# Graph convolution and five-step gated graph layer with residuals and normalisation

A Trainium2 kernel in raw Bass, and a series of changes to it. Each change is traced through the code, then its result is given.

The 128 graphs are handled as 32 quads of four, in eight groups of four quads; each group takes 20 steps, one per quad and layer of the gated recurrence. While group g goes through the recurrence, the same slots prepare the convolution layer of group g + 1 (`next_at`) and finish the normalisation and output of group g - 1 (`last_at`). `over_groups` lays out groups -1 to 8 for PE, ScalarE, VectorE and GpSimd, and SP keeps its own queue of loads and stores. PE makes the products and transposes in eight PSUM banks, ScalarE and VectorE evacuate and combine them with hi/lo splits, and GpSimd does part of the elementwise work. Order between engines, and much of the order within one, comes from counting semaphores, most with thresholds worked out from the step, quad or group index.

## The inputs

The reference program's inputs, by name, type and shape:

~~~text
x: float32 [128, 128, 128]
adj: float32 [128, 128, 128]
nodemask: float32 [128, 128]
L0_gnn_alpha: float32 [1]
L0_gnn_W: float32 [128, 128]
L0_gnn_b: float32 [128]
L1_gnn_weight: float32 [5, 128, 128]
L1_gnn_w_ih: float32 [384, 128]
L1_gnn_w_hh: float32 [384, 128]
L1_gnn_b_ih: float32 [384]
L1_gnn_b_hh: float32 [384]
~~~

## The kernel

This version passes the check below.

~~~python
from contextlib import ExitStack
import concourse.bass as bass
from concourse import mybir
P = 128
QUADS = 4
BATCH = 4
COLS = BATCH * P
MESSAGE_SCALE = 1024.0
EPS = 1e-5
F32 = mybir.dt.float32
F32R = mybir.dt.float32r
F16 = mybir.dt.float16
ALU = mybir.AluOpType
ACT = mybir.ActivationFunctionType
AX_X = mybir.AxisListType.X
def resnorm_graph_kernel(nc, x, adj, nodemask, alpha, w0, b0, weight, w_ih, w_hh, b_ih, b_hh, out):
    GRAPHS, NODES, FEATS = x.shape
    LAYERS = weight.shape[0]
    GATES = w_ih.shape[0] // FEATS
    assert NODES == P and FEATS == P and GRAPHS == P and GATES == 3
    NQ = GRAPHS // BATCH
    GROUPS = NQ // QUADS
    STEPS = LAYERS * QUADS
    assert GROUPS * QUADS == NQ and GROUPS % 2 == 0 and LAYERS == 5
    x_v = x.rearrange("(m b) n f -> m n b f", b=BATCH)
    adj_v = adj.rearrange("(m b) i j -> m i b j", b=BATCH)
    out_v = out.rearrange("(m b) n f -> m n b f", b=BATCH)
    with ExitStack() as ctx:
        def sb(name, shape, dt=F32):
            return ctx.enter_context(nc.sbuf_tensor(name, shape, dt))
        def sem(name):
            return ctx.enter_context(nc.semaphore(name))
        ident = sb("ident", [P, P])
        w_ih_in = sb("w_ih_in", [P, GATES, P])
        w_hh_in = sb("w_hh_in", [P, GATES, P])
        weight_in = sb("weight_in", [P, LAYERS, P])
        w0_in = sb("w0_in", [P, P])
        mask_in = sb("mask_in", [P, P])
        bias_in = sb("bias_in", [P, P])
        alpha_col = sb("alpha_col", [P, 1])
        b0_rows = sb("b0_rows", [P, P])
        w_ihT = sb("w_ihT", [P, GATES * P])
        weightT = sb("weightT", [P, LAYERS, P])
        miscT = sb("miscT", [P, 3, P])
        w0T, maskT, biasT = (miscT[:, i, :] for i in range(3))
        w_hh_hi = sb("w_hh_hi", [P, GATES * P], F32R)
        w_hh_lo = sb("w_hh_lo", [P, GATES * P], F32R)
        msg_hi = sb("msg_hi", [P, LAYERS, GATES * P], F32R)
        msg_lo = sb("msg_lo", [P, LAYERS, GATES * P], F32R)
        bias_rz = sb("bias_rz", [P, 2])
        eps_tile = sb("eps_tile", [P, BATCH])
        minus_half = sb("minus_half", [P, BATCH])
        adj_raw = sb("adj_raw", [P, QUADS, COLS])
        x_raw = sb("x_raw", [P, QUADS, COLS])
        deg_sum = sb("deg_sum", [P, BATCH])
        deg = sb("deg", [P, BATCH])
        d_inv = sb("d_inv", [P, QUADS, BATCH])
        xd = sb("xd", [P, 2, COLS])
        normT = sb("normT", [P, 2, COLS])
        convT = sb("convT", [P, COLS])
        y0 = sb("y0", [P, COLS])
        s0 = sb("s0", [P, QUADS, COLS])
        adj01 = sb("adj01", [P, 2, QUADS, COLS], F16)
        x1 = sb("x1", [P, 2, QUADS, COLS])
        stats0 = sb("stats0", [P, BATCH, 6])
        mv0 = sb("mv0", [P, QUADS, BATCH, 2])
        ve0 = sb("ve0", [P, QUADS, BATCH])
        rstd0 = sb("rstd0", [P, QUADS, BATCH])
        shift0 = sb("shift0", [P, QUADS, BATCH])
        h = sb("h", [P, QUADS, COLS])
        h_hi = sb("h_hi", [P, QUADS, COLS], F32R)
        h_lo = sb("h_lo", [P, QUADS, COLS], F32R)
        nat_hi = sb("nat_hi", [P, 2, COLS], F16)
        nat_lo = sb("nat_lo", [P, 2, COLS], F16)
        agg_hi = sb("agg_hi", [P, 2, COLS], F32R)
        agg_lo = sb("agg_lo", [P, 2, COLS], F32R)
        r_gate = sb("r_gate", [P, COLS])
        z_gate = sb("z_gate", [P, COLS])
        cand = sb("cand", [P, COLS])
        n_gate = sb("n_gate", [P, 2, COLS])
        diff = sb("diff", [P, COLS])
        w = sb("w", [P, QUADS, COLS])
        stats1 = sb("stats1", [P, BATCH, 6])
        mv1 = sb("mv1", [P, QUADS, BATCH, 2])
        ve1 = sb("ve1", [P, QUADS, BATCH])
        rstd1 = sb("rstd1", [P, QUADS, BATCH])
        shift1 = sb("shift1", [P, QUADS, BATCH])
        names = ("ps_t", "ps_agg", "ps_r", "ps_z", "ps_in", "ps_hn", "ps_a", "ps_b")
        ps_t, ps_agg, ps_r, ps_z, ps_in, ps_hn, ps_a, ps_b = (
            ctx.enter_context(nc.psum_tensor(name, [P, COLS], F32)) for name in names)
        bias_zeroed = sem("bias_zeroed")
        consts_set = sem("consts_set")
        ident_set = sem("ident_set")
        first_in = sem("first_in")
        scalars_in = sem("scalars_in")
        weights_in = sem("weights_in")
        misc_turned = sem("misc_turned")
        misc_set = sem("misc_set")
        biases_set = sem("biases_set")
        weights_turned = sem("weights_turned")
        turned_set = sem("turned_set")
        w_hh_hi_set = sem("w_hh_hi_set")
        w_hh_lo_set = sem("w_hh_lo_set")
        msg_mm = sem("msg_mm")
        msg_hi_set = sem("msg_hi_set")
        msg_lo_set = sem("msg_lo_set")
        adj_in = [sem(f"adj_in{q}") for q in range(QUADS)]
        x_in = [sem(f"x_in{q}") for q in range(QUADS)]
        deg_sum_done = sem("deg_sum_done")
        deg_done = sem("deg_done")
        adj01_done = sem("adj01_done")
        d_inv_done = sem("d_inv_done")
        xd_done = sem("xd_done")
        adjT_mm = sem("adjT_mm")
        normT_done = sem("normT_done")
        conv_mm = sem("conv_mm")
        convT_done = sem("convT_done")
        lin_mm = sem("lin_mm")
        y0_done = sem("y0_done")
        s0_done = sem("s0_done")
        mv0_done = sem("mv0_done")
        ve0_done = sem("ve0_done")
        rstd0_done = sem("rstd0_done")
        shift0_done = sem("shift0_done")
        x1_done = sem("x1_done")
        turn_mm = sem("turn_mm")
        nat_hi_done = sem("nat_hi_done")
        nat_lo_done = sem("nat_lo_done")
        agg_mm = sem("agg_mm")
        agg_hi_done = sem("agg_hi_done")
        agg_lo_done = sem("agg_lo_done")
        r_mm = sem("r_mm")
        hn_mm = sem("hn_mm")
        in_mm = sem("in_mm")
        z_mm = sem("z_mm")
        r_done = sem("r_done")
        z_done = sem("z_done")
        rh_done = sem("rh_done")
        cand_done = sem("cand_done")
        n_done = sem("n_done")
        diff_done = sem("diff_done")
        zdiff_done = sem("zdiff_done")
        h_done = sem("h_done")
        h_hi_done = sem("h_hi_done")
        h_lo_done = sem("h_lo_done")
        h0_done = sem("h0_done")
        last_turn_mm = sem("last_turn_mm")
        w_done = sem("w_done")
        mv1_done = sem("mv1_done")
        ve1_done = sem("ve1_done")
        rstd1_done = sem("rstd1_done")
        shift1_done = sem("shift1_done")
        out_done = sem("out_done")
        stored = [sem(f"stored{q}") for q in range(QUADS)]
        block = ctx.enter_context(nc.Block())
        def quad_cols(b):
            return slice(b * P, (b + 1) * P)
        def by_graph(ap):
            return ap.rearrange("p (b c) -> p b c", b=BATCH)
        def wait(engine, semaphore, count):
            if not isinstance(count, int) or count > 0:
                engine.wait_ge(semaphore, count)
        def over_groups(engine, group):
            group(-1, 1, False, False, True)
            group(0, 0, False, True, True)
            with engine.Fori(0, (GROUPS - 2) // 2) as i:
                group(2 * i + 1, 1, True, True, True)
                group(2 * i + 2, 0, True, True, True)
            group(GROUPS - 1, 1, True, True, False)
            group(GROUPS, 0, True, False, False)
        def there(s, before, here, after):
            return before if s < 0 else here if s < STEPS else after
        def quad_at(s, phase, pace):
            k, rest = divmod(s - phase, pace)
            return k if rest == 0 and 0 <= k < QUADS else None
        DEGREE, SCALE, SPREAD, LINEAR, RESIDUAL, STATS, RSTD, NORMED = range(8)
        FIRST_L0 = STEPS - QUADS - NORMED
        TURN_SLOT, MESSAGE_SLOT = FIRST_L0 + 3, FIRST_L0 + 6
        def next_at(s, phase, here):
            return quad_at(s, phase, QUADS) if here else quad_at(s, phase + FIRST_L0, 1)
        LAST_STATS, LAST_RSTD, LAST_NORMED = 2, 3, 4
        def last_at(s, phase, here):
            return quad_at(s, phase, QUADS) if here else quad_at(s, phase - LAST_STATS, 1)
        def adjT_bank(here):
            return ps_a if here else ps_in
        MSG_BANKS = (ps_z, ps_t, ps_r, ps_agg, ps_hn)
        def first_group(before, here):
            return not before and here
        def setup_slot(s, slot, before, here):
            return not before and not here and s == slot
        @block.sync
        def _(sp):
            def load(m, k):
                wait(sp, adjT_mm, m - QUADS + 1)
                wait(sp, adj01_done, m - QUADS + 1)
                sp.dma_start(by_graph(adj_raw[:, k, :]), adj_v[m]).then_inc(adj_in[k], 16)
                wait(sp, s0_done, m - QUADS + 1)
                sp.dma_start(by_graph(x_raw[:, k, :]), x_v[m]).then_inc(x_in[k], 16)
            def store(m, q):
                wait(sp, out_done, m + 1)
                sp.dma_start(out_v[m], by_graph(w[:, q, :])).then_inc(stored[q], 16)
            behind = 3 * QUADS - 1
            for m in range(behind):
                load(m, m % QUADS)
            rounds = (NQ - behind) // QUADS
            with sp.Fori(0, rounds) as i:
                for k in range(QUADS):
                    load(QUADS * i + behind + k, (behind + k) % QUADS)
                    store(QUADS * i + k, k)
            for m in range(behind + rounds * QUADS, NQ):
                load(m, m % QUADS)
                store(m - behind, (m - behind) % QUADS)
            for m in range(NQ - behind, NQ):
                store(m, m % QUADS)
            for q in range(QUADS):
                sp.wait_ge(stored[q], 16 * GROUPS)
        @block.tensor
        def _(pe):
            pe.wait_ge(ident_set, 2)
            pe.wait_ge(first_in, 16 * 4)
            for i, a in enumerate((w0_in, mask_in, bias_in)):
                last = nc.tensor.transpose(ps_z[:, quad_cols(i)], a[:], ident[:])
            last.then_inc(misc_turned, 1)
            def turn_weights():
                pe.wait_ge(weights_in, 16 * 3)
                turns = [(ps_r, g, w_ih_in[:, g, :]) for g in range(GATES)]
                turns += [(ps_hn, g, w_hh_in[:, g, :]) for g in range(GATES)]
                turns += [(ps_hn, GATES, weight_in[:, LAYERS - 1, :])]
                turns += [(ps_agg, l, weight_in[:, l, :]) for l in range(LAYERS - 1)]
                for bank, i, a in turns:
                    last = nc.tensor.transpose(bank[:, quad_cols(i)], a, ident[:])
                last.then_inc(weights_turned, 1)
            def message_weights():
                pe.wait_ge(misc_set, 1)
                pe.wait_ge(turned_set, 3)
                pe.wait_ge(w_hh_lo_set, 1)
                for l, bank in enumerate(MSG_BANKS):
                    nc.tensor.matmul(bank[:, 0:GATES * P], weightT[:, l, :], w_ihT[:], start=True, stop=True)\
                        .then_inc(msg_mm, 1)
            def product(bank, weights, moving, start, stop):
                (w_hi, w_lo), (m_hi, m_lo) = weights, moving
                nc.tensor.matmul(bank[:], w_lo, m_hi, start=start, stop=False)
                nc.tensor.matmul(bank[:], w_hi, m_lo, start=False, stop=False)
                return nc.tensor.matmul(bank[:], w_hi, m_hi, start=False, stop=stop)
            def group(g, par, before, here, after):
                for s in range(STEPS):
                    n = STEPS * g + s
                    q, l = s % QUADS, s // QUADS
                    s1, s2 = s + 1, s + 2
                    state = (h_hi[:, q, :], h_lo[:, q, :])
                    msgs = (agg_hi[:, s % 2, :], agg_lo[:, s % 2, :])
                    def w_state(gate):
                        return w_hh_hi[:, quad_cols(gate)], w_hh_lo[:, quad_cols(gate)]
                    def w_msgs(gate):
                        return msg_hi[:, l, quad_cols(gate)], msg_lo[:, l, quad_cols(gate)]
                    if setup_slot(s, TURN_SLOT, before, here):
                        turn_weights()
                    if setup_slot(s, MESSAGE_SLOT, before, here):
                        message_weights()
                    if here:
                        if first_group(before, here) and s == 0:
                            pe.wait_ge(msg_lo_set, LAYERS)
                        wait(pe, h_hi_done, n + 1)
                        wait(pe, h_lo_done, n + 1)
                        wait(pe, r_done, n)
                        product(ps_r, w_state(0), state, True, False)
                        wait(pe, agg_hi_done, n + 1)
                        wait(pe, agg_lo_done, n + 1)
                        product(ps_r, w_msgs(0), msgs, False, True).then_inc(r_mm, 1)
                    if here:
                        wait(pe, rh_done, n)
                        product(ps_hn, w_state(2), state, True, True).then_inc(hn_mm, 1)
                    if there(s1, before, here, after):
                        wait(pe, nat_hi_done, n + 2)
                        wait(pe, nat_lo_done, n + 2)
                        wait(pe, adj01_done, QUADS * (g + s1 // STEPS) + s1 % QUADS + 1)
                        wait(pe, agg_lo_done, n + 1)
                        for b in range(BATCH):
                            edges = adj01[:, (par + s1 // STEPS) % 2, s1 % QUADS, quad_cols(b)]
                            nc.tensor.matmul(ps_agg[:, quad_cols(b)], nat_lo[:, s1 % 2, quad_cols(b)], edges,
                                             start=True, stop=False)
                            last = nc.tensor.matmul(ps_agg[:, quad_cols(b)], nat_hi[:, s1 % 2, quad_cols(b)], edges,
                                                    start=False, stop=True)
                        last.then_inc(agg_mm, 1)
                    k = next_at(s, LINEAR, here)
                    if after and k is not None:
                        m = QUADS * (g + 1) + k
                        wait(pe, xd_done, m + 1)
                        wait(pe, normT_done, m + 1)
                        wait(pe, convT_done, m)
                        if before:
                            wait(pe, w_done, QUADS * g)
                        for b in range(BATCH):
                            last = nc.tensor.matmul(ps_b[:, quad_cols(b)], xd[:, k % 2, quad_cols(b)],
                                                    normT[:, k % 2, quad_cols(b)], start=True, stop=True)
                        last.then_inc(conv_mm, 1)
                    if here:
                        wait(pe, cand_done, n)
                        product(ps_in, w_msgs(2), msgs, True, True).then_inc(in_mm, 1)
                    q2, l2 = s2 % QUADS, s2 % STEPS // QUADS
                    g2 = g + s2 // STEPS
                    if l2 == 0 and (before if s2 < STEPS else here):
                        wait(pe, h_done, n + 2 - QUADS + 1)
                        wait(pe, w_done, QUADS * (g2 - 1) + q2)
                        wait(pe, convT_done, QUADS * (g2 + 1) if there(s2, before, here, after) else NQ)
                        for b in range(BATCH):
                            last = nc.tensor.transpose(ps_b[:, quad_cols(b)], h[:, q2, quad_cols(b)], ident[:])
                        last.then_inc(last_turn_mm, 1)
                    if there(s2, before, here, after):
                        if l2 == 0:
                            wait(pe, x1_done, QUADS * g2 + q2 + 1)
                        else:
                            wait(pe, h_done, n + 2 - QUADS + 1)
                        if s1 % STEPS // QUADS == 0:
                            wait(pe, h0_done, QUADS * (g + s1 // STEPS) + s1 % QUADS + 1)
                        else:
                            wait(pe, nat_lo_done, n + 2)
                        for b in range(BATCH):
                            a = x1[:, (par + s2 // STEPS) % 2, q2, quad_cols(b)] if l2 == 0 else h[:, q2, quad_cols(b)]
                            last = nc.tensor.transpose(ps_t[:, quad_cols(b)], a, ident[:])
                        last.then_inc(turn_mm, 1)
                    k = next_at(s, SCALE, here)
                    if after and k is not None:
                        m = QUADS * (g + 1) + k
                        pe.wait_ge(adj_in[k], 16 * (g + 2))
                        wait(pe, y0_done if here else normT_done, m)
                        for b in range(BATCH):
                            last = nc.tensor.transpose(adjT_bank(here)[:, quad_cols(b)], adj_raw[:, k, quad_cols(b)],
                                                       ident[:])
                        last.then_inc(adjT_mm, 1)
                    if here:
                        wait(pe, z_done, n)
                        product(ps_z, w_state(1), state, True, False)
                        product(ps_z, w_msgs(1), msgs, False, True).then_inc(z_mm, 1)
                    k = next_at(s, LINEAR, here)
                    if after and k is not None:
                        wait(pe, convT_done, QUADS * (g + 1) + k + 1)
                        wait(pe, y0_done, QUADS * (g + 1) + k)
                        if first_group(before, True) and k == 0:
                            pe.wait_ge(misc_set, 1)
                        for b in range(BATCH):
                            last = nc.tensor.matmul(ps_a[:, quad_cols(b)], convT[:, quad_cols(b)], w0T,
                                                    start=True, stop=True)
                        last.then_inc(lin_mm, 1)
            over_groups(pe, group)
        @block.scalar
        def _(act):
            act.dma_start(w0_in[:], w0).then_inc(first_in, 16)
            act.dma_start(mask_in[:], nodemask).then_inc(first_in, 16)
            act.wait_ge(bias_zeroed, 1)
            act.dma_start(bias_in[0:GATES, :], b_ih.rearrange("(g c) -> g c", g=GATES)).then_inc(first_in, 16)
            act.dma_start(bias_in[GATES:2 * GATES, :], b_hh.rearrange("(g c) -> g c", g=GATES)).then_inc(first_in, 16)
            act.dma_start(w_ih_in[:], w_ih.rearrange("(g c) e -> c g e", g=GATES)).then_inc(weights_in, 16)
            act.dma_start(weight_in[:], weight.rearrange("l d e -> d l e")).then_inc(weights_in, 16)
            act.dma_start(w_hh_in[:], w_hh.rearrange("(g c) e -> c g e", g=GATES)).then_inc(weights_in, 16)
            def turn_weights():
                act.wait_ge(weights_turned, 1)
                nc.scalar.activation(w_ihT[:], ps_r[:, 0:GATES * P], ACT.Copy).then_inc(turned_set, 1)
                nc.scalar.activation(w_hh_hi[:], ps_hn[:, 0:GATES * P], ACT.Copy).then_inc(w_hh_hi_set, 1)
                nc.scalar.activation(weightT[:, 0:LAYERS - 1, :].rearrange("p l d -> p (l d)"), ps_agg[:],
                                     ACT.Copy).then_inc(turned_set, 1)
                act.wait_ge(w_hh_lo_set, 1)
                nc.scalar.activation(weightT[:, LAYERS - 1, :], ps_hn[:, GATES * P:], ACT.Copy)\
                    .then_inc(turned_set, 1)
            def message_weights():
                for l, bank in enumerate(MSG_BANKS):
                    act.wait_ge(msg_mm, l + 1)
                    nc.scalar.activation(msg_hi[:, l, :], bank[:, 0:GATES * P], ACT.Copy,
                                         scale=1.0 / MESSAGE_SCALE).then_inc(msg_hi_set, 1)
            def group(g, par, before, here, after):
                for s in range(STEPS):
                    n = STEPS * g + s
                    s2, s1 = s + 2, s + 1
                    q2, l2 = s2 % QUADS, s2 % STEPS // QUADS
                    par2 = (par + s2 // STEPS) % 2
                    k0 = next_at(s, NORMED, here) if after else None
                    k1 = last_at(s, LAST_NORMED, here) if before else None
                    def normed(graphs):
                        last0 = last1 = None
                        for b in graphs:
                            if k0 is not None:
                                wait(act, shift0_done, QUADS * (g + 1) + k0 + 1)
                                last0 = nc.scalar.activation(
                                    x1[:, 1 - par, k0, quad_cols(b)], s0[:, k0, quad_cols(b)], ACT.Identity,
                                    bias=shift0[:, k0, b:b + 1], scale=rstd0[:, k0, b:b + 1])
                            if k1 is not None:
                                wait(act, shift1_done, QUADS * (g - 1) + k1 + 1)
                                last1 = nc.scalar.activation(
                                    w[:, k1, quad_cols(b)], w[:, k1, quad_cols(b)], ACT.Identity,
                                    bias=shift1[:, k1, b:b + 1], scale=rstd1[:, k1, b:b + 1])
                        return last0, last1
                    if setup_slot(s, TURN_SLOT, before, here):
                        turn_weights()
                    if setup_slot(s, MESSAGE_SLOT, before, here):
                        message_weights()
                    if first_group(before, here) and s == 0:
                        act.wait_ge(biases_set, 1)
                    if there(s - 1, before, here, after):
                        wait(act, z_mm, n)
                        wait(act, zdiff_done, n - 1)
                        nc.scalar.activation(z_gate[:], ps_z[:], ACT.Sigmoid, bias=bias_rz[:, 1:2]).then_inc(z_done, 1)
                    if there(s1, before, here, after):
                        if s1 % STEPS // QUADS == 0:
                            wait(act, h0_done, QUADS * (g + s1 // STEPS) + s1 % QUADS + 1)
                        else:
                            wait(act, h_done, n + 1 - QUADS + 1)
                        nc.scalar.activation(h_hi[:, s1 % QUADS, :], h[:, s1 % QUADS, :],
                                             ACT.Copy).then_inc(h_hi_done, 1)
                    if here:
                        wait(act, r_mm, n + 1)
                        wait(act, rh_done, n)
                        nc.scalar.activation(r_gate[:], ps_r[:], ACT.Sigmoid, bias=bias_rz[:, 0:1]).then_inc(r_done, 1)
                    if there(s1, before, here, after):
                        wait(act, agg_mm, n + 2)
                        wait(act, z_mm, n)
                        nc.scalar.activation(agg_hi[:, s1 % 2, :], ps_agg[:], ACT.Copy).then_inc(agg_hi_done, 1)
                    k = next_at(s, LINEAR, here)
                    if after and k is not None:
                        m = QUADS * (g + 1) + k
                        wait(act, conv_mm, m + 1)
                        wait(act, lin_mm, m)
                        nc.scalar.activation(convT[:], ps_b[:], ACT.Copy).then_inc(convT_done, 1)
                    normed(range(BATCH // 2))
                    if here:
                        wait(act, cand_done, n + 1)
                        wait(act, h_done, n - 1)
                        nc.scalar.activation(n_gate[:, s % 2, :], cand[:], ACT.Tanh,
                                             bias=biasT[:, 2:3]).then_inc(n_done, 1)
                    if there(s2, before, here, after):
                        wait(act, agg_mm, n + 1)
                        if l2 == 0:
                            wait(act, x1_done, QUADS * (g + s2 // STEPS) + q2 + 1)
                            nc.scalar.activation(nat_hi[:, s2 % 2, :], x1[:, par2, q2, :], ACT.Copy,
                                                 scale=MESSAGE_SCALE).then_inc(nat_hi_done, 1)
                            wait(act, turn_mm, n + 3)
                            wait(act, h_done, n + 2 - QUADS + 1)
                            nc.scalar.activation(h[:, q2, :], ps_t[:], ACT.Copy).then_inc(h0_done, 1)
                        else:
                            wait(act, turn_mm, n + 3)
                            nc.scalar.activation(nat_hi[:, s2 % 2, :], ps_t[:], ACT.Copy,
                                                 scale=MESSAGE_SCALE).then_inc(nat_hi_done, 1)
                    last0, last1 = normed(range(BATCH // 2, BATCH))
                    if k0 is not None:
                        last0.then_inc(x1_done, 1)
                    if k1 is not None:
                        last1.then_inc(out_done, 1)
            over_groups(act, group)
        @block.vector
        def _(dve):
            dve.wait_ge(misc_turned, 1)
            nc.vector.tensor_copy(miscT[:].rearrange("p i c -> p (i c)"), ps_z[:, 0:3 * P]).then_inc(misc_set, 1)
            dve.wait_ge(misc_set, 1)
            nc.vector.tensor_tensor(bias_rz[:], biasT[:, 0:2], biasT[:, GATES:GATES + 2], ALU.add)\
                .then_inc(biases_set, 1)
            dve.wait_ge(scalars_in, 16 * 2)
            def turn_weights():
                dve.wait_ge(w_hh_hi_set, 1)
                nc.vector.tensor_tensor(w_hh_lo[:], ps_hn[:, 0:GATES * P], w_hh_hi[:].bitcast(F32), ALU.subtract)\
                    .then_inc(w_hh_lo_set, 1)
            def message_weights():
                for l, bank in enumerate(MSG_BANKS):
                    dve.wait_ge(msg_hi_set, l + 1)
                    nc.vector.scalar_tensor_tensor(msg_lo[:, l, :], bank[:, 0:GATES * P], 1.0 / MESSAGE_SCALE,
                                                   msg_hi[:, l, :].bitcast(F32), ALU.mult, ALU.subtract)\
                        .then_inc(msg_lo_set, 1)
            def norm_stats(src, stats, mv, mv_sem):
                for b in range(BATCH):
                    nc.vector.bn_stats(stats[:, b, :], src[:, quad_cols(b)])
                dve.drain()
                for b in range(BATCH):
                    last = nc.vector.bn_aggr(mv[:, b, :], stats[:, b, :])
                last.then_inc(mv_sem, 1)
            def group(g, par, before, here, after):
                for s in range(STEPS):
                    n = STEPS * g + s
                    s2, s1 = s + 2, s + 1
                    q2, l2 = s2 % QUADS, s2 % STEPS // QUADS
                    g2 = g + s2 // STEPS
                    par2 = (par + s2 // STEPS) % 2
                    if setup_slot(s, TURN_SLOT, before, here):
                        turn_weights()
                    if setup_slot(s, MESSAGE_SLOT, before, here):
                        message_weights()
                    k = next_at(s, NORMED, here)
                    if after and k is not None:
                        wait(dve, rstd0_done, QUADS * (g + 1) + k + 1)
                        nc.vector.scalar_tensor_tensor(shift0[:, k, :], mv0[:, k, :, 0], -1.0,
                                                       rstd0[:, k, :], ALU.mult, ALU.mult)\
                            .then_inc(shift0_done, 1)
                    k = last_at(s, LAST_NORMED, here)
                    if before and k is not None:
                        wait(dve, rstd1_done, QUADS * (g - 1) + k + 1)
                        nc.vector.scalar_tensor_tensor(shift1[:, k, :], mv1[:, k, :, 0], -1.0,
                                                       rstd1[:, k, :], ALU.mult, ALU.mult)\
                            .then_inc(shift1_done, 1)
                    if here:
                        wait(dve, hn_mm, n + 1)
                        wait(dve, r_done, n + 1)
                        wait(dve, n_done, n)
                        nc.vector.scalar_tensor_tensor(cand[:], ps_hn[:], biasT[:, 5:6], r_gate[:], ALU.add, ALU.mult)\
                            .then_inc(rh_done, 1)
                        wait(dve, rh_done, n + 1)
                        wait(dve, in_mm, n + 1)
                        nc.vector.tensor_tensor(cand[:], ps_in[:], cand[:], ALU.add).then_inc(cand_done, 1)
                    if there(s1, before, here, after):
                        wait(dve, agg_hi_done, n + 2)
                        nc.vector.tensor_tensor(agg_lo[:, s1 % 2, :], ps_agg[:], agg_hi[:, s1 % 2, :].bitcast(F32),
                                                ALU.subtract).then_inc(agg_lo_done, 1)
                    if there(s - 1, before, here, after):
                        wait(dve, zdiff_done, n)
                        nc.vector.tensor_tensor(h[:, (s - 1) % QUADS, :], n_gate[:, (s - 1) % 2, :], diff[:],
                                                ALU.add).then_inc(h_done, 1)
                    if there(s2, before, here, after):
                        wait(dve, nat_hi_done, n + 3)
                        src = x1[:, par2, q2, :] if l2 == 0 else ps_t[:]
                        nc.vector.scalar_tensor_tensor(nat_lo[:, s2 % 2, :], src, MESSAGE_SCALE, nat_hi[:, s2 % 2, :],
                                                       ALU.mult, ALU.subtract).then_inc(nat_lo_done, 1)
                    if l2 == 0 and (before if s2 < STEPS else here):
                        m = QUADS * (g2 - 1) + q2
                        wait(dve, last_turn_mm, m + 1)
                        if before and s2 >= STEPS:
                            for q in [0] if q2 == 0 else range(1, QUADS):
                                dve.wait_ge(stored[q], 16 * g)
                        for b in range(BATCH):
                            last = nc.vector.scalar_tensor_tensor(
                                w[:, q2, quad_cols(b)], ps_b[:, quad_cols(b)], maskT[:, bass.ds(BATCH * m + b, 1)],
                                x1[:, 1 - par2, q2, quad_cols(b)], ALU.mult, ALU.add)
                        last.then_inc(w_done, 1)
                    def residual(k):
                        m = QUADS * (g + 1) + k
                        wait(dve, s0_done, m)
                        wait(dve, lin_mm, m + 1)
                        for b in range(BATCH):
                            last = nc.vector.scalar_tensor_tensor(y0[:, quad_cols(b)], ps_a[:, quad_cols(b)],
                                                                  d_inv[:, k, b:b + 1], b0_rows[:], ALU.mult, ALU.add)
                        last.then_inc(y0_done, 1)
                        wait(dve, y0_done, m + 1)
                        dve.wait_ge(x_in[k], 16 * (g + 2))
                        wait(dve, x1_done, m - QUADS + 1)
                        nc.vector.scalar_tensor_tensor(s0[:, k, :], y0[:], 0.0, x_raw[:, k, :], ALU.max, ALU.add)\
                            .then_inc(s0_done, 1)
                    def scale(k):
                        m = QUADS * (g + 1) + k
                        wait(dve, adjT_mm, m + 1)
                        wait(dve, conv_mm, m - 1)
                        nc.vector.scalar_tensor_tensor(
                            by_graph(normT[:, k % 2, :]), by_graph(adjT_bank(here)[:]), alpha_col[:],
                            ident[:].unsqueeze(1).to_broadcast([P, BATCH, P]), ALU.mult, ALU.add)\
                            .then_inc(normT_done, 1)
                    def statistics(k):
                        wait(dve, s0_done, QUADS * (g + 1) + k + 1)
                        wait(dve, mv0_done, QUADS * (g + 1) + k)
                        norm_stats(s0[:, k, :], stats0, mv0[:, k, :, :], mv0_done)
                    def degree(k):
                        m = QUADS * (g + 1) + k
                        dve.wait_ge(adj_in[k], 16 * (g + 2))
                        wait(dve, deg_done, m)
                        nc.vector.reduce_sum(deg_sum[:], by_graph(adj_raw[:, k, :]), axis=AX_X)\
                            .then_inc(deg_sum_done, 1)
                        wait(dve, d_inv_done, m)
                        wait(dve, deg_sum_done, m + 1)
                        nc.vector.tensor_scalar(deg[:], deg_sum[:], alpha_col[:], 1.0, ALU.mult, ALU.add)\
                            .then_inc(deg_done, 1)
                    def pattern(k):
                        wait(dve, agg_mm, STEPS * g)
                        nc.vector.tensor_scalar(adj01[:, 1 - par, k, :], adj_raw[:, k, :], 0.0, None,
                                                ALU.not_equal).then_inc(adj01_done, 1)
                    pieces = [(RESIDUAL, residual), (SCALE, scale), (STATS, statistics), (DEGREE, degree),
                              (SPREAD, pattern)]
                    if after:
                        for phase, piece in pieces:
                            k = next_at(s, phase, here)
                            if k is not None:
                                piece(k)
                    k = last_at(s, LAST_STATS, here)
                    if before and k is not None:
                        if k > 0:
                            dve.wait_ge(mv1_done, QUADS * (g - 1) + k)
                        norm_stats(w[:, k, :], stats1, mv1[:, k, :, :], mv1_done)
            over_groups(dve, group)
        @block.gpsimd
        def _(pool):
            nc.gpsimd.memset(bias_in[:], 0.0).then_inc(bias_zeroed, 1)
            nc.gpsimd.memset(ident[:], 0.0).then_inc(ident_set, 1)
            pool.wait_ge(ident_set, 1)
            nc.gpsimd.affine_select(out=ident[:], in_=ident[:], compare_op=ALU.not_equal, fill=1.0, base=0,
                                    pattern=[[-1, P]], channel_multiplier=1).then_inc(ident_set, 1)
            pool.dma_start(alpha_col[:], alpha.rearrange("(a n) -> a n", a=1).to_broadcast([P, 1]))\
                .then_inc(scalars_in, 16)
            pool.dma_start(b0_rows[:], b0.rearrange("(a n) -> a n", a=1).to_broadcast([P, P])).then_inc(scalars_in, 16)
            nc.gpsimd.memset(eps_tile[:], EPS).then_inc(consts_set, 1)
            nc.gpsimd.memset(minus_half[:], -0.5).then_inc(consts_set, 1)
            pool.wait_ge(consts_set, 2)
            def norm_scale(mv, mv_sem, ve, ve_sem, rstd, rstd_sem, m, k):
                wait(pool, mv_sem, m + 1)
                nc.gpsimd.tensor_tensor(ve[:, k, :], mv[:, k, :, 1], eps_tile[:], ALU.add)\
                    .then_inc(ve_sem, 1)
                wait(pool, ve_sem, m + 1)
                nc.gpsimd.tensor_tensor(rstd[:, k, :], ve[:, k, :], minus_half[:], ALU.pow)\
                    .then_inc(rstd_sem, 1)
            def group(g, par, before, here, after):
                for s in range(STEPS):
                    n = STEPS * g + s
                    s1 = s + 1
                    if there(s - 1, before, here, after):
                        wait(pool, n_done, n)
                        wait(pool, h_done, n - 1)
                        nc.gpsimd.tensor_tensor(diff[:], h[:, (s - 1) % QUADS, :], n_gate[:, (s - 1) % 2, :],
                                                ALU.subtract).then_inc(diff_done, 1)
                        wait(pool, diff_done, n)
                        wait(pool, z_done, n)
                        nc.gpsimd.tensor_tensor(diff[:], diff[:], z_gate[:], ALU.mult).then_inc(zdiff_done, 1)
                    if there(s1, before, here, after):
                        wait(pool, h_hi_done, n + 2)
                        nc.gpsimd.tensor_tensor(h_lo[:, s1 % QUADS, :], h[:, s1 % QUADS, :], h_hi[:, s1 % QUADS, :].bitcast(F32),
                                                ALU.subtract).then_inc(h_lo_done, 1)
                    k = next_at(s, SPREAD, here)
                    if after and k is not None:
                        m = QUADS * (g + 1) + k
                        wait(pool, d_inv_done, m + 1)
                        pool.wait_ge(x_in[k], 16 * (g + 2))
                        wait(pool, conv_mm, m - 1)
                        nc.gpsimd.tensor_tensor(by_graph(xd[:, k % 2, :]), by_graph(x_raw[:, k, :]),
                                                d_inv[:, k, :].unsqueeze(2).to_broadcast([P, BATCH, P]),
                                                ALU.mult).then_inc(xd_done, 1)
                    k = next_at(s, SCALE, here)
                    if after and k is not None:
                        m = QUADS * (g + 1) + k
                        wait(pool, deg_done, m + 1)
                        wait(pool, y0_done, m - QUADS + 1)
                        nc.gpsimd.tensor_tensor(d_inv[:, k, :], deg[:], minus_half[:], ALU.pow).then_inc(d_inv_done, 1)
                    k = next_at(s, RSTD, here)
                    if after and k is not None:
                        m = QUADS * (g + 1) + k
                        wait(pool, x1_done, m - QUADS + 1)
                        norm_scale(mv0, mv0_done, ve0, ve0_done, rstd0, rstd0_done, m, k)
                    k = last_at(s, LAST_RSTD, here)
                    if before and k is not None:
                        m = QUADS * (g - 1) + k
                        norm_scale(mv1, mv1_done, ve1, ve1_done, rstd1, rstd1_done, m, k)
            over_groups(pool, group)
_INS = ["x", "adj", "nodemask", "L0_gnn_alpha", "L0_gnn_W", "L0_gnn_b", "L1_gnn_weight", "L1_gnn_w_ih",
        "L1_gnn_w_hh", "L1_gnn_b_ih", "L1_gnn_b_hh"]
def kernel(**inputs):
    import numpy as _np
    import concourse.bacc as _bacc
    from concourse import mybir as _mybir
    from concourse.bass_utils import run_bass_kernel_spmd as _run
    nc = _bacc.Bacc("TRN2", target_bir_lowering=False, num_devices=1)
    arrays, args = {}, []
    for name in _INS:
        a = _np.ascontiguousarray(inputs[name])
        arrays[f"in_{name}_dram"] = a
        args.append(nc.dram_tensor(f"in_{name}_dram", a.shape, _mybir.dt.from_np(a.dtype), kind="ExternalInput").ap())
    shape = inputs["x"].shape
    args.append(nc.dram_tensor("out_dram", shape, _mybir.dt.float32, kind="ExternalOutput").ap())
    resnorm_graph_kernel(nc, *args)
    r = _run(nc, [arrays], core_ids=[0])
    return r.results[0]["out_dram"]
~~~

## The check

Each version is built for the chip and then run in the instruction-level simulator with its race detector on. The run must end, and the outputs must be finite and agree with the reference within bounds. A version can fail by a data race (a PSUM bank conflict among them), a semaphore race, a deadlock, NaN or inf, wrong values, a read of memory that it has not written, or a refusal by the build. The simulator fills memory that was never written with NaN and refuses most reads of bytes that still belong to an earlier tile.

## Change 1, to the kernel above

~~~diff
--- before.py
+++ after.py
@@ -196,22 +196,25 @@
                 sp.dma_start(by_graph(adj_raw[:, k, :]), adj_v[m]).then_inc(adj_in[k], 16)
                 wait(sp, s0_done, m - QUADS + 1)
                 sp.dma_start(by_graph(x_raw[:, k, :]), x_v[m]).then_inc(x_in[k], 16)
-            def store(m, q):
-                wait(sp, out_done, m + 1)
-                sp.dma_start(out_v[m], by_graph(w[:, q, :])).then_inc(stored[q], 16)
-            behind = 3 * QUADS - 1
-            for m in range(behind):
-                load(m, m % QUADS)
-            rounds = (NQ - behind) // QUADS
-            with sp.Fori(0, rounds) as i:
-                for k in range(QUADS):
-                    load(QUADS * i + behind + k, (behind + k) % QUADS)
-                    store(QUADS * i + k, k)
-            for m in range(behind + rounds * QUADS, NQ):
-                load(m, m % QUADS)
-                store(m - behind, (m - behind) % QUADS)
-            for m in range(NQ - behind, NQ):
-                store(m, m % QUADS)
+            def group(g, par, before, here, after, more):
+                for s in range(STEPS):
+                    k = last_at(s, LAST_NORMED + 1, here)
+                    if before and k is not None:
+                        m = QUADS * (g - 1) + k
+                        wait(sp, out_done, m + 1)
+                        sp.dma_start(out_v[m], by_graph(w[:, k, :])).then_inc(stored[k], 16)
+                    k = next_at(s, RESIDUAL + 1, here)
+                    if more and k is not None:
+                        load(QUADS * (g + 2) + k, k)
+            for k in range(QUADS):
+                load(k, k)
+            group(-1, 1, False, False, True, True)
+            group(0, 0, False, True, True, True)
+            with sp.Fori(0, (GROUPS - 4) // 2) as i:
+                group(2 * i + 1, 1, True, True, True, True)
+                group(2 * i + 2, 0, True, True, True, True)
+            for g in range(GROUPS - 3, GROUPS + 1):
+                group(g, g % 2, True, g < GROUPS, g < GROUPS - 1, g < GROUPS - 2)
             for q in range(QUADS):
                 sp.wait_ge(stored[q], 16 * GROUPS)
         @block.tensor
~~~

On `nc.sync`, the lag-based load and store loops become a `group` schedule placing each store at `last_at(s, LAST_NORMED + 1, here)` and each load after the first four at `next_at(s, RESIDUAL + 1, here)`. Two things are to be checked: whether no wait in the new SP order depends on a transfer queued behind it, and whether the `group` calls load and store every `m` exactly once, in its own slot.

With `here`, SP's store of quad k stands at slot 5 + 4k and waits `out_done`, raised by ScalarE at slot 4 + 4k. The load at 5 + 4k waits `adjT_mm`, `adj01_done` and `s0_done` for quad 4(g + 1) + k, made at slots 1 + 4k, 2 + 4k and 4 + 4k. Without `here`, loads at 14 + k follow `s0` at 13 + k, and stores at 3 + k follow `out_done` at 2 + k. VectorE asks for `stored[0]` at slot 18 and for `stored[3]` at 19, after the stores at 5 and 17; a loaded quad is first read in the next group. Each SP wait points to an earlier slot, so no circle closes.

The prologue loads m = 0 to 3. Groups -1 to 5 have `more` and load 4(g + 2) + k, which is 4 to 31. `Fori` makes 2 trips for groups 1 to 4, and the list covers 5 to 8; these eight store 4(g - 1) + k, which is 0 to 31. Each slot's semaphore therefore collects 8 × 16 = 128, as `16 * (g + 2)` and `16 * GROUPS` require.

Verdict: it passes the check.

Result: the version passed the check.

## Change 2, to the kernel above

~~~diff
--- before.py
+++ after.py
@@ -174,10 +174,12 @@
             k, rest = divmod(s - phase, pace)
             return k if rest == 0 and 0 <= k < QUADS else None
         DEGREE, SCALE, SPREAD, LINEAR, RESIDUAL, STATS, RSTD, NORMED = range(8)
-        FIRST_L0 = STEPS - QUADS - NORMED
+        START = (0, 1, 2, 3, 4, 5, 6, 7)
+        FIRST_L0 = STEPS - QUADS - START[NORMED]
         TURN_SLOT, MESSAGE_SLOT = FIRST_L0 + 3, FIRST_L0 + 6
+        DVE_ORDER = (0, 1, 2, 3, 4)
         def next_at(s, phase, here):
-            return quad_at(s, phase, QUADS) if here else quad_at(s, phase + FIRST_L0, 1)
+            return quad_at(s, phase, QUADS) if here else quad_at(s, START[phase] + FIRST_L0, 1)
         LAST_STATS, LAST_RSTD, LAST_NORMED = 2, 3, 4
         def last_at(s, phase, here):
             return quad_at(s, phase, QUADS) if here else quad_at(s, phase - LAST_STATS, 1)
@@ -528,7 +530,6 @@
                         last.then_inc(w_done, 1)
                     def residual(k):
                         m = QUADS * (g + 1) + k
-                        wait(dve, s0_done, m)
                         wait(dve, lin_mm, m + 1)
                         for b in range(BATCH):
                             last = nc.vector.scalar_tensor_tensor(y0[:, quad_cols(b)], ps_a[:, quad_cols(b)],
@@ -567,6 +568,8 @@
                                                 ALU.not_equal).then_inc(adj01_done, 1)
                     pieces = [(RESIDUAL, residual), (SCALE, scale), (STATS, statistics), (DEGREE, degree),
                               (SPREAD, pattern)]
+                    if not here:
+                        pieces = [pieces[i] for i in DVE_ORDER]
                     if after:
                         for phase, piece in pieces:
                             k = next_at(s, phase, here)
~~~

The change adds the tables `START` and `DVE_ORDER` for groups without `here`, and removes `wait(dve, s0_done, m)` from `residual`. Two things are to be checked: whether each write of `y0` is ordered after the previous quad's `s0` instruction has read it, in both schedules, and whether `START` and `DVE_ORDER` give every engine matching slots for each phase in groups without `here`.

`y0` is a single buffer. `residual(k)` writes it, and its `s0` instruction then reads all 512 columns and raises `s0_done`. With `here`, `residual(k)` stands at slot 4 + 4k and `statistics(k)`, which waits `s0_done`, at 5 + 4k, ahead of the next write at 8 + 4k. In group -1 quads are one slot apart: `residual(1)` and `statistics(0)` share slot 14, and `pieces` puts RESIDUAL first. Quad 1's write has only `wait(dve, lin_mm, m + 1)`, count 2. PE raises that behind `y0_done` at 1, which covers quad 0's writes of `y0` but not the `s0` read after them. No semaphore orders the write behind that read.

VectorE's queue is strict FIFO and `scale(3)` and `pattern(2)` lie between, so a chip's values would likely stand; the detector's rule is what breaks.

`START` gives each phase its own number, `FIRST_L0` stays 9, and `DVE_ORDER` is the identity. All engines agree on slots, and `residual(1)` stays ahead of `statistics(0)`, so the write of `y0` is a data race.

Verdict: it fails with a data race.

Result: the version failed with a data race.

~~~text
RaceCondition: Single-core race (core 0)
WRITE(y0) without proper synchronization with prior op READ(y0) which is DVE instruction #21, but this WRITE is only synchronized with DVE instructions through #20.
Prior Instruction I-6258 : DVE TensorScalarPtr wait:S[x_in0]>=16 out=[dt.float32@s0_set:[[2048, 128], [1, 512]]] in=[dt.float32@y0_set:[[512, 128], [1, 512]], 0, dt.float32@x_raw_set:[[2048, 128], [1, 512]]] op0=AluOpType.max reverse0=False op1=AluOpType.add reverse1=False apply_transpose=False is_tensor_scalar_addr=False is_scalar_tensor_tensor=True is_tensor_tensor_scan=False negate_second_output=False  update:S[s0_done]++1
[cut]
~~~

## Change 3, to the kernel above

~~~diff
--- before.py
+++ after.py
@@ -561,22 +561,11 @@
                         wait(dve, deg_sum_done, m + 1)
                         nc.vector.tensor_scalar(deg[:], deg_sum[:], alpha_col[:], 1.0, ALU.mult, ALU.add)\
                             .then_inc(deg_done, 1)
-                    def pattern(k):
+                    k = next_at(s, SPREAD, here)
+                    if after and k is not None:
                         wait(dve, agg_mm, STEPS * g)
                         nc.vector.tensor_scalar(adj01[:, 1 - par, k, :], adj_raw[:, k, :], 0.0, None,
                                                 ALU.not_equal).then_inc(adj01_done, 1)
-                    pieces = [(RESIDUAL, residual), (SCALE, scale), (STATS, statistics), (DEGREE, degree),
-                              (SPREAD, pattern)]
-                    if after:
-                        for phase, piece in pieces:
-                            k = next_at(s, phase, here)
-                            if k is not None:
-                                piece(k)
-                    k = last_at(s, LAST_STATS, here)
-                    if before and k is not None:
-                        if k > 0:
-                            dve.wait_ge(mv1_done, QUADS * (g - 1) + k)
-                        norm_stats(w[:, k, :], stats1, mv1[:, k, :, :], mv1_done)
             over_groups(dve, group)
         @block.gpsimd
         def _(pool):
@@ -614,6 +603,12 @@
                         wait(pool, h_hi_done, n + 2)
                         nc.gpsimd.tensor_tensor(h_lo[:, s1 % QUADS, :], h[:, s1 % QUADS, :], h_hi[:, s1 % QUADS, :].bitcast(F32),
                                                 ALU.subtract).then_inc(h_lo_done, 1)
+                    k = next_at(s, SCALE, here)
+                    if after and k is not None:
+                        m = QUADS * (g + 1) + k
+                        wait(pool, deg_done, m + 1)
+                        wait(pool, y0_done, m - QUADS + 1)
+                        nc.gpsimd.tensor_tensor(d_inv[:, k, :], deg[:], minus_half[:], ALU.pow).then_inc(d_inv_done, 1)
                     k = next_at(s, SPREAD, here)
                     if after and k is not None:
                         m = QUADS * (g + 1) + k
@@ -623,12 +618,6 @@
                         nc.gpsimd.tensor_tensor(by_graph(xd[:, k % 2, :]), by_graph(x_raw[:, k, :]),
                                                 d_inv[:, k, :].unsqueeze(2).to_broadcast([P, BATCH, P]),
                                                 ALU.mult).then_inc(xd_done, 1)
-                    k = next_at(s, SCALE, here)
-                    if after and k is not None:
-                        m = QUADS * (g + 1) + k
-                        wait(pool, deg_done, m + 1)
-                        wait(pool, y0_done, m - QUADS + 1)
-                        nc.gpsimd.tensor_tensor(d_inv[:, k, :], deg[:], minus_half[:], ALU.pow).then_inc(d_inv_done, 1)
                     k = next_at(s, RSTD, here)
                     if after and k is not None:
                         m = QUADS * (g + 1) + k
~~~

On VectorE the change inlines `pattern` and removes the `pieces` loop and the `LAST_STATS` block; on GpSimd it moves the `d_inv` step ahead of `xd`. Two things are to be checked: whether every wait on `deg_done`, `normT_done`, `y0_done`, `s0_done`, `mv0_done` and `mv1_done` has an instruction that raises it, and whether `d_inv` and `xd` keep their dependencies in the new Pool order.

`degree`, `scale`, `residual` and `statistics` stay defined with their `then_inc`s, but the deleted `piece(k)` was the line that called them. GpSimd's `wait(pool, deg_done, m + 1)` needs 1 at slot 10 of group -1, while the count stays 0: GpSimd stalls there.

On GpSimd, `d_inv` of quad k stands at slot 10 + k in group -1 and `xd` at 11 + k, which waits `d_inv_done`. In slot 11 `d_inv` of quad 1 now precedes `xd` of quad 0, and neither needs the other. The order itself holds.

What decides is the inlined read of `adj_raw`. SP fills slot 0 and raises `adj_in[0]` by 16; the wait on it stood in `degree`, two slots before `pattern`. Now the body has only `wait(dve, agg_mm, STEPS * g)`, whose count -20 emits nothing. VectorE reaches slot 11 having waited for `misc_turned`, `misc_set` and `scalars_in`, which say nothing of SP's load. GpSimd issues the `scalars_in` transfers before it stalls, so this read comes before the deadlock. It races the transfer, which the Trainium skill's "DMA: Bandwidth & Descriptors" counts as landed only at the full 16.

Verdict: it fails with a data race.

Result: the version failed with a data race.

~~~text
RaceCondition: Single-core race (core 0)
READ(adj_raw) without proper synchronization with prior op WRITE(adj_raw) that updates adj_in0 to 16, but this READ only waited on adj_in0 >= 0. The prior op is SDMA packets on HWDGE queue of SP (qSPDynamicHW) engines 0,1,2,3,4,5,6,7,8,9,10,11,12,13,14,15 (#0 on engine 0).
Prior Instruction I-52 :  SP DMACopy out=[dt.float32@adj_raw_set:[[2048, 128], [128, 4], [1, 128]]] in=[dt.float32@in_adj_dram_set:[[128, 128], [16384, 4], [1, 128]]] queue=qSPDynamicHW mode=Copy oob_is_err=True cce_op=AluOpType.bypass single_packet=False ant_dge_precooked=True  update:S[adj_in0]+=16
[cut]
~~~
